# A change to a kernel

A Trainium2 kernel in raw Bass. Each change is traced through the code before it is run; then its result is given, and at the end why.

## The inputs

From the reference program:

~~~python
kernel_name = 'mk_conv_preact_d4_conv_nchw64_r2_d1e8b8'
~~~

The reference program's inputs, by name, type and shape:

~~~text
x: float32 [32, 32, 32, 32]
L0_conv_Wg: float32 [32, 8]
L0_conv_bg: float32 [8]
L0_conv_Wexp: float32 [8, 32, 32, 3, 3]
L0_conv_bexp: float32 [8, 32]
L1_conv_w_route: float32 [4, 32]
L1_conv_b_route: float32 [4]
L1_conv_w_experts: float32 [4, 32, 32, 3, 3]
L2_conv_codebook: float32 [512, 32]
L3_conv_w_grid: float32 [18, 32]
L3_conv_b_grid: float32 [18]
L3_conv_w_conv: float32 [32, 32, 3, 3]
~~~

## The kernel

This version passes the check below. Parts that the changes do not touch are left out, as marked.

~~~python
from contextlib import ExitStack
import numpy as np
import concourse.bass as bass
from concourse import mybir
ALU = mybir.AluOpType
ACT = mybir.ActivationFunctionType
AX = mybir.AxisListType
# ... lines 8 to 13 stand in the diff
GROUPS = B // IMG
P = IMG * C
# ... lines 16 to 26 left out
G1 = W + 2
TAPS = 9
CODES = 512
CCH = CODES // 128
TILES = PIX // 128
CORN = 4
TROWS = 9 * 128
XP3 = TROWS + G1 + 2
ROW = TAPS * CORN * C
TC = TAPS * C
# ... lines 37 to 42 stand in the diff
def build(nc, A, out):
    ctx = ExitStack()
    with ctx:
        def sb(name, shape, dt=F32):
            return ctx.enter_context(nc.sbuf_tensor(name, shape, dt))
        def bank(name):
            return ctx.enter_context(nc.psum_tensor(name, [128, 512], F32))
        def sem(name):
            return ctx.enter_context(nc.semaphore(name))
        ident = sb("ident_sb", [128, 128])
# ... lines 53 to 59 stand in the diff
        bexp = sb("bexp_sb", [128, 2])
        wg = sb("wg_sb", [3 * C, E0])
        bg = sb("bg_sb", [PATCHES, IMG, E0])
# ... lines 63 to 72 stand in the diff
        xres = sb("xres", [128, PIX])
        xfin = sb("xfin", [128, PIX])
        xlast = sb("xlast", [128, PIX])
# ... lines 76 to 79 left out
        nr = sb("nr", [128, 4])
# ... lines 81 to 92 stand in the diff
        rt_t = sb("rt_t", [IMG * E0, PATCHES])
# ... lines 94 to 99 left out
        xp1 = sb("xp1", [128, G1 * G1])
        sm1 = sb("sm1", [128, 4, E1])
# ... lines 102 to 108 stand in the diff
        xp3 = sb("xp3", [128, XP3])
        NK = IMG * TILES * TAPS
        pos = sb("pos", [128, 2, IMG, TILES * TAPS])
# ... lines 112 to 114 left out
        idx = sb("idx_sb", [128, IMG, TILES, TAPS])
        wq = sb("wq", [128, IMG, TILES, TAPS * CORN])
        idx_slot = sb("idx_slot", [128, TILES, TAPS], U32)
# ... lines 118 to 128 stand in the diff
        loaded = sem("loaded")
        zeroed = sem("zeroed")
        sq_ready = sem("sq_ready")
        norms_ready = sem("norms_ready")
# ... lines 133 to 162 left out
        score_done = sem("score_done")
        onehot_ready = sem("onehot_ready")
# ... lines 165 to 181 stand in the diff
        conv3_done = sem("conv3_done")
        fin_ready = sem("fin_ready")
        stored = sem("stored")
# ... lines 185 to 204 stand in the diff
            for dst, src in (
                (ident[:], A["ident"]), (pick[:], A["pick_expert"]), (sume[:], A["sum_experts"]),
                (same[:], A["same_image"]), (rank[:], A["first_rank"]), (grid[:], A["grid"]),
                (w0[:], A["Wexp"]), (bexp[:], A["bexp"]), (bg[:], A["bg"].partition_broadcast(PATCHES)),
            ):
                sp.dma_start(dst, src).then_inc(loaded, 16)
            sp.wait_ge(zeroed, 1)
            for i in range(IMG):
                r = slice(C * i, C * (i + 1))
                sp.dma_start(wgrid[r, 2 * TAPS * i:2 * TAPS * (i + 1)], A["w_grid"]).then_inc(loaded, 16)
            sp.dma_start(wg[2 * C:3 * C, :], A["Wg"]).then_inc(loaded, 16)
            def load_x(g):
# ... lines 217 to 225 stand in the diff
                sp.sem_inc(sp_passed, 1)
                sp.dma_start(win_dram.rearrange("i (c n) s -> (i c) (n s)", c=C),
                             win.rearrange("p n s -> p (n s)")).then_inc(win_out, 16)
                sp.wait_ge(win_out, 16 * (g + 1))
                sp.sem_inc(sp_passed, 1)
                sp.wait_ge(tabled[IMG - 1], 16 * g)
                sp.sem_inc(sp_passed, 1)
                for i in range(IMG):
                    for dy in range(3):
                        n = CUT if dy == 2 else CUT - 1
                        sp.dma_start(xs0[C * dy:C * (dy + 1), i, :, 0:n],
                                     win_dram[i].rearrange("(p c) s -> c p s", c=C)[:, :, dy * WIN:dy * WIN + n]
                                     ).then_inc(xs0_loaded, 16)
                sp.wait_ge(yc_done, NV * (g + 1) + AHEAD)
                sp.wait_ge(y_in, 16 * g)
                for i in range(IMG):
                    sp.dma_start(y_dram[i].rearrange("(p c) s -> c p s", c=C),
                                 yc[C * i:C * (i + 1), :].rearrange("c (p s) -> c p s", s=PS * PS)
# ... lines 244 to 296 stand in the diff
                r = slice(C * i, C * (i + 1))
                act.dma_start(wmix[r], A["w_mix"]).then_inc(loaded, 16)
# ... lines 299 to 306 stand in the diff
                act.dma_start(wc[0:n, r, :], A["w_conv"][128 * r:128 * r + n, :]).then_inc(loaded, 16)
            act.wait_ge(loaded, LOADS)
# ... lines 309 to 321 stand in the diff
                    for i in range(IMG):
                        n = IMG * (NV * g + v) + i
                        for h in range(2):
                            act.wait_ge(conv0_done, 2 * n + h + 1)
                            if h == 0:
# ... lines 327 to 398 stand in the diff
                for h in range(2):
                    dve.bn_stats(stats[:, h, :], src[:, h * 512:(h + 1) * 512])
# ... lines 401 to 403 left out
                dve.tensor_scalar(ve[:], mv[:, 1:2], EPS, None, ALU.add).then_inc(var_ready, 1)
# ... lines 405 to 412 left out
                dve.drain()
# ... lines 414 to 432 stand in the diff
                dve.drain()
# ... lines 434 to 442 left out
                dve.tensor_reduce(win[:, :, WIN * WIN].rearrange("p (v h) -> p v h", h=NV),
                                  bass.AP(a.tensor, a.offset, [a.ap[0], [PS * NV, NV], [1, NV], [NV, WIN]]),
                                  AX.X, ALU.add)
# ... lines 446 to 451 stand in the diff
                dve.drain()
# ... lines 453 to 456 left out
                dve.tensor_tensor(lg[:, 1], lg[:, 0], per_image(mx[:, 0]), ALU.subtract).then_inc(diff_ready, 1)
# ... lines 458 to 469 left out
                dve.tensor_tensor(lg[:, 5], lg[:, 4], per_image(mx[:, 1]), ALU.mult).then_inc(route_ready, 1)
                dve.wait_ge(route_t, g + 1)
                dve.tensor_copy(rt_t[:], P0[0:IMG * E0, 64:64 + PATCHES]).then_inc(route_t_sb, 1)
                dve.wait_ge(route_b, g + 1)
                dve.tensor_copy(rtb[:], P1[:, 0:2 * IMG * PATCHES].rearrange("p (k n) -> p k n", n=PATCHES)
# ... lines 475 to 480 stand in the diff
                        e = ex0[:, i % 2].rearrange("p h (n s) -> p h n s", s=PS * PS)
# ... lines 482 to 495 stand in the diff
                dve.tensor_reduce(sm1[:, 0, 0:1], grid1, AX.XY, ALU.add)
                dve.drain()
                dve.tensor_scalar(sm1[:, 3, :], wroute[:], sm1[:, 0, 0:1], 1.0 / PIX, ALU.mult, ALU.mult
                                  ).then_inc(pooled, 1)
                dve.wait_ge(rlog_ready, g + 1)
                dve.tensor_tensor(sm1[:, 1, :], P0[:, 0:E1], broute[:], ALU.add).then_inc(z_ready, 1)
                dve.wait_ge(ez_ready, g + 1)
                dve.tensor_scalar(sm1[:, 2, :], sm1[:, 2, :], 1.0, None, ALU.add)
                dve.drain()
                dve.reciprocal(sm1[:, 0, :], sm1[:, 2, :])
                dve.drain()
                dve.tensor_scalar(mix[:], wmix[:, 0, :], sm1[:, 0, 0:1], None, ALU.mult)
                for e in range(1, E1):
                    dve.drain()
                    dve.scalar_tensor_tensor(out=mix[:], in0=wmix[:, e, :], scalar=sm1[:, 0, e:e + 1], in1=mix[:],
                                             op0=ALU.mult, op1=ALU.add)
                dve.drain()
# ... lines 513 to 548 stand in the diff
                ht = TILES // 2
                for h in range(2):
                    for a in range(2):
                        src = PP[h][:, 0:ht * IMG * 2 * TAPS].rearrange(
# ... lines 553 to 560 stand in the diff
                                      grid[:, a:a + 1, :].broadcast_to([128, IMG, TILES * TAPS]), ALU.add)
# ... lines 562 to 588 left out
                for q in range(CORN):
                    wy = (far if q // 2 else over)[:, 1]
                    wx = (far if q % 2 else over)[:, 0]
                    dve.tensor_tensor(wq[:].rearrange("p i t (k q) -> p (i t k) q", q=CORN)[:, :, q], wx, wy, ALU.mult)
                dve.drain()
# ... lines 594 to 646 stand in the diff
                    m = pe.matmul(P0[0:PATCHES, E0 * i:E0 * (i + 1)], xs0[2 * C:3 * C, i, :, CUT - 1],
# ... lines 648 to 650 left out
                pe.sem_inc(pe_passed, 1)
                pe.transpose(P0[0:IMG * E0, 64:64 + PATCHES], lg[:, 5].rearrange("p i e -> p (i e)"),
                             ident[0:PATCHES, 0:PATCHES]).then_inc(route_t, 1)
                pe.wait_ge(route_t_sb, g + 1)
                pe.wait_ge(cells_sb, 3 * IMG * g)
# ... lines 656 to 659 left out
                pe.sem_inc(pe_passed, 1)
                def conv(v, i):
                    n = IMG * (NV * g + v) + i
                    pe.wait_ge(relu_done, 2 * (n - 1) + AHEAD)
# ... lines 664 to 670 left out
                def add_up(v, i):
                    n = IMG * (NV * g + v) + i
                    pe.wait_ge(gated, n + 1)
                    if i == 0:
                        pe.wait_ge(yc_done, NV * g + v + AHEAD)
# ... lines 676 to 679 left out
                with pe.Fori(0, NV) as v:
                    for i in range(IMG):
# ... lines 682 to 689 stand in the diff
                grid1 = xp1[:].rearrange("p (h w) -> p h w", w=G1)
                for h in range(2):
                    for k in range(TAPS):
# ... lines 693 to 747 stand in the diff
                    n = IMG * 2 * TAPS
# ... lines 749 to 778 stand in the diff
    pick = np.zeros((IMG * E0, 2 * IMG, 128), f)
# ... lines 780 to 791 left out
    return {
# ... lines 793 to 796 left out
        "code_iota": np.tile(np.arange(CODES, dtype=f), (128, 1)),
# ... lines 798 to 828 left out
~~~

## The check

Each version is built for the chip and then run in the instruction-level simulator with its race detector on. The run must end, and the outputs must be finite and agree with the reference within bounds. A version can fail by a data race, a semaphore race, a deadlock, NaN or inf, wrong values, a read of memory that it has not written, or a refusal by the build. The simulator fills memory that was never written with NaN and refuses most reads of bytes that still belong to an earlier tile.

## Change 1, to the kernel above

~~~diff
--- before.py
+++ after.py
@@ -8,6 +8,8 @@
 F32 = mybir.dt.float32
 I32 = mybir.dt.int32
 U32 = mybir.dt.uint32
+BF16 = mybir.dt.bfloat16
+F16 = mybir.dt.float16
 B, C, H, W = 32, 32, 32, 32
 PIX = H * W
 IMG = 4
@@ -37,6 +39,7 @@
 EPS = 1e-5
 AHEAD = 3
 STORED_AHEAD = 16 * (IMG + 1)
+PARTS = 3
 INPUTS = ["x", "Wg", "bg", "Wexp", "bexp", "w_route", "b_route", "w_mix", "codebook", "codebook_t",
           "w_grid", "b_grid", "w_conv", "ident", "pick_expert", "sum_experts", "same_image",
           "code_iota", "first_rank", "grid"]
@@ -53,7 +56,7 @@
         pick = sb("pick_sb", [IMG * E0, 2 * IMG, 128])
         sume = sb("sume_sb", [128, C])
         same = sb("same_sb", [128, 128])
-        iota = sb("iota_sb", [128, CODES])
+        iota = sb("iota_sb", [128, CODES], F16)
         rank = sb("rank_sb", [PATCHES, IMG, E0])
         grid = sb("grid_sb", [128, 2, TILES * TAPS])
         w0 = sb("w0", [3 * C, 3, 2, 128])
@@ -63,10 +66,10 @@
         wmix = sb("wmix", [128, E1, TC])
         wroute = sb("wroute", [128, E1])
         broute = sb("broute", [128, E1])
-        cb2 = sb("cb2", [C + 1, CODES])
-        cbsq = sb("cbsq", [C, CODES])
+        cb2 = sb("cb2", [128, CODES])
         negone = sb("negone", [C, 1])
-        codes = sb("codes", [128, CCH, C])
+        codes = sb("codes", [128, CCH * C])
+        codes_b = sb("codes_b", [128, PARTS, CCH * C], BF16)
         wgrid = sb("wgrid", [128, IMG * 2 * TAPS])
         bgrid = sb("bgrid", [128, 2 * TAPS])
         wc = sb("wc", [128, 3, C])
@@ -81,12 +84,12 @@
         xp0 = sb("xp0", [128, G0 * G0])
         arena = sb("arena", [128, IMG * PATCHES * CUT])
         xs0 = arena[0:3 * C, :].rearrange("p (i n s) -> p i n s", i=IMG, s=CUT)
-        onehot = arena[:, 0:2 * CODES].rearrange("p (b n) -> p b n", b=2)
-        onehot_t = arena[:, 2 * CODES:4 * CODES].rearrange("p (b n) -> p b n", b=2)
-        o3 = 4 * CODES
-        xs3 = arena[:, o3:o3 + 2 * TROWS].rearrange("p (b n) -> p b n", b=2)
-        o3 += 2 * TROWS
-        cells = arena[:, o3:o3 + TROWS]
+        xs3 = arena[:, 0:2 * TROWS].rearrange("p (b n) -> p b n", b=2)
+        cells = arena[:, 2 * TROWS:3 * TROWS]
+        cbsq = arena[0:C, 0:CODES]
+        iota_f = arena[:, CODES:2 * CODES]
+        qx = arena[:, 0:PIX].rearrange("p (t c) -> p t c", c=128)
+        codes_rest = arena[:, 2 * CODES:2 * CODES + CCH * C]
         rowsum = sb("rowsum", [128, G0, NV])
         lg = sb("lg", [PATCHES, 6, IMG, E0])
         mx = sb("mx", [PATCHES, 3, IMG])
@@ -102,7 +105,10 @@
         mix = sb("mix", [128, TC])
         bd1 = sb("bd1", [128, TAPS, 128])
         xn2 = sb("xn2", [128, PIX])
-        xs2 = sb("xs2", [C + 1, 2, 128])
+        xs2 = sb("xs2", [128, IMG, 128])
+        onehot = sb("onehot", [128, 2, CODES], BF16)
+        onehot_t = sb("onehot_t", [128, 2, CODES], BF16)
+        ident_b = sb("ident_b", [128, 128], BF16)
         top = sb("top", [128, 2, 8])
         code = sb("code", [128, 2, 8], U32)
         q2 = sb("q2", [128, PIX])
@@ -118,11 +124,12 @@
         w_slot = sb("w_slot", [128, TILES, TAPS * CORN])
         ring = sb("ring", [128, TILES, ROW])
         pair = sb("pair", [128, TAPS, 2, C])
-        samp = sb("samp", [128, 2, TC])
-        samp_t = sb("samp_t", [128, 3, 256])
+        samp = sb("samp", [128, TC])
+        samp_t = sb("samp_t", [128, 3, 128])
         fin = sb("fin", [128, PIX])
-        P0, P1, P2, P3, P4, PT, PT2, PO = [bank(f"bank{n}") for n in range(8)]
-        PP = [P0, P1, P2, P3]
+        P0, P1, P2, P3, P4, P5, PT, PO = [bank(f"bank{n}") for n in range(8)]
+        PP = [P0, P1, P2, P3, P4]
+        SCORES = [P0, P1, P3, P5]
         win_dram = nc.dram_tensor("windows", [IMG, C * PATCHES, WROW], F32).ap()
         y_dram = nc.dram_tensor("y_patches", [IMG, C * PATCHES, PS * PS], F32).ap()
         table = [nc.dram_tensor(f"cells_{i}", [TROWS, CORN * C], F32).ap() for i in range(IMG)]
@@ -165,17 +172,18 @@
         turned = sem("turned")
         turned_sb = sem("turned_sb")
         q_done = sem("q_done")
-        q_sb = sem("q_sb")
+        qx_ready = sem("qx_ready")
+        qx_turned = sem("qx_turned")
         xn3_ready = sem("xn3_ready")
         flat3_ready = sem("flat3_ready")
         off_done = sem("off_done")
-        off_read = sem("off_read")
-        xs3_loaded = sem("xs3_loaded")
+        xs3_loaded = [sem("xs3_loaded_even"), sem("xs3_loaded_odd")]
         cells_t = sem("cells_t")
         cells_sb = sem("cells_sb")
         tabled = [sem(f"tabled{i}") for i in range(IMG)]
         granted = sem("granted")
-        gathered = [sem(f"gathered{t}") for t in range(TILES)]
+        gathered = [sem("gathered_even"), sem("gathered_odd")]
+        tile_ready = sem("tile_ready")
         samp_ready = sem("samp_ready")
         samp_turned = sem("samp_turned")
         samp_sb = sem("samp_sb")
@@ -185,20 +193,15 @@
         pe_passed, dve_passed = sem("pe_passed"), sem("dve_passed")
         pool_passed, sp_passed = sem("pool_passed"), sem("sp_passed")
         block = ctx.enter_context(nc.Block())
-        def schedule(eng, front, late, back):
-            for part in front:
-                part(0)
-            late(0)
+        def schedule(eng, front, tile, end):
+            front(0, lambda *a: None, lambda i: None)
             with eng.Fori(0, GROUPS - 1) as g:
-                for i in range(IMG):
-                    back(g, i, stage=True)
-                    if i < IMG - 1:
-                        front[i](g + 1)
-                late(g + 1)
+                front(g + 1, lambda i, t, *a: tile(g, i, t, *a), lambda i: end(g, i))
             for i in range(IMG):
-                back(GROUPS - 1, i, stage=i < IMG - 1)
-        def view0(t, i, v):
-            pass
+                tile(GROUPS - 1, i, 0)
+                with eng.Fori(1, TILES) as t:
+                    tile(GROUPS - 1, i, t)
+                end(GROUPS - 1, i)
         @block.sync
         def _(sp):
             sp.sem_inc(stored, STORED_AHEAD)
@@ -217,9 +220,8 @@
                 sp.wait_ge(x3_ready, g)
                 sp.dma_start(xres[:], A["x"].rearrange("(g p) n -> g p n", p=P)[bass.ds(g, 1)]
                              .rearrange("g p n -> (g p) n")).then_inc(x_loaded, 16)
-            def front0(g):
-                if isinstance(g, int):
-                    load_x(g)
+            def front(g, tile, end):
+                load_x(g)
                 sp.wait_ge(win_ready, g + 1)
                 sp.sem_inc(sp_passed, 1)
                 sp.wait_ge(xs0_loaded, 16 * 3 * IMG * g)
@@ -244,53 +246,63 @@
                                  ).then_inc(y_out, 16)
                 sp.wait_ge(y_out, 16 * IMG * (g + 1))
                 sp.dma_start(yb[:], y_dram.rearrange("i (c n) s -> (i c) (n s)", c=C)).then_inc(y_in, 16)
-            def front1(g):
+                end(0)
+                end(1)
+                def shift(i):
+                    if i >= 2:
+                        sp.wait_ge(cells_t, IMG * g + i - 1)
+                    for q in range(CORN):
+                        f = (q // 2) * G1 + q % 2
+                        sp.dma_start(xs3[C * q:C * (q + 1), i % 2, :],
+                                     xp3[C * i:C * (i + 1), f:f + TROWS]).then_inc(xs3_loaded[i % 2], 16)
+                def write_table(i):
+                    sp.wait_ge(cells_sb, 3 * (IMG * g + i + 1))
+                    sp.sem_inc(sp_passed, 1)
+                    if not isinstance(g, int):
+                        sp.wait_ge(samp_ready, TILES * (IMG * (g - 1) + i + 1))
+                        sp.sem_inc(sp_passed, 1)
+                    sp.dma_start(table[i].rearrange("(n p) c -> p n c", p=128),
+                                 cells.rearrange("p (n c) -> p n c", c=128)).then_inc(tabled[i], 16)
+                sp.wait_ge(xn3_ready, g + 1)
+                shift(0)
+                shift(1)
+                for i in range(IMG):
+                    write_table(i)
+                    if i + 2 < IMG:
+                        shift(i + 2)
+                    if i == 0:
+                        end(2)
+                end(3)
+            def tile(g, i, t):
                 pass
-            def write_table(g, i):
-                sp.wait_ge(xn3_ready, g + 1)
-                if i >= 2:
-                    sp.wait_ge(cells_t, IMG * g + i - 1)
-                for q in range(CORN):
-                    f = (q // 2) * G1 + q % 2
-                    sp.dma_start(xs3[C * q:C * (q + 1), i % 2, :],
-                                 xp3[C * i:C * (i + 1), f:f + TROWS]).then_inc(xs3_loaded, 16)
-                sp.wait_ge(cells_sb, 3 * (IMG * g + i + 1))
-                sp.sem_inc(sp_passed, 1)
-                if isinstance(g, int):
-                    assert g == 0
-                else:
-                    sp.wait_ge(samp_ready, TILES * (IMG * (g - 1) + i + 1))
-                    sp.sem_inc(sp_passed, 1)
-                sp.dma_start(table[i].rearrange("(n p) c -> p n c", p=128),
-                             cells.rearrange("p (n c) -> p n c", c=128)).then_inc(tabled[i], 16)
-            def front2(g):
-                for i in range(IMG - 1):
-                    write_table(g, i)
-            def late(g):
-                write_table(g, IMG - 1)
-            def back(g, i, stage):
-                if i == 0 and not isinstance(g, int):
-                    load_x(g + 1)
-                sp.wait_ge(fin_ready, TILES // 2 * (IMG * g + i + 1) + AHEAD)
+            def end(g, i):
+                sp.wait_ge(fin_ready, TILES * (IMG * g + i + 1))
                 sp.wait_ge(stored, 16 * (IMG * g + i) + STORED_AHEAD)
                 rows = A["out"].rearrange("(n p) m -> n p m", p=C)
                 sp.dma_start(rows[bass.ds(IMG * g + i, 1)].rearrange("n p m -> (n p) m"),
                              fin[C * i:C * (i + 1), :]).then_inc(stored, 16)
-            schedule(sp, [front0, front1, front2], late, back)
+            schedule(sp, front, tile, end)
             sp.wait_ge(stored, 16 * B + STORED_AHEAD)
         @block.gpsimd
         def _(pool):
+            def seen(n):
+                pool.wait_ge(gathered[n % 2], 16 * TAPS * (TILES * IMG // 2 * g + n // 2 + 1))
+                pool.sem_inc(tile_ready, 1)
             with pool.Fori(0, GROUPS) as g:
                 for i in range(IMG):
                     pool.wait_ge(tabled[i], 16 * (g + 1))
                     for t in range(TILES):
-                        pool.wait_ge(granted, IMG * TILES * g + TILES * i + t + 1)
+                        n = TILES * i + t
+                        pool.wait_ge(granted, IMG * TILES * g + n + 1)
                         pool.sem_inc(pool_passed, 1)
                         for k in range(TAPS):
                             pool.indirect_dma_start(
                                 ring[:, t, CORN * C * k:CORN * C * (k + 1)], None, table[i],
                                 bass.IndirectOffsetOnAxis(ap=idx_slot[:, t, k:k + 1], axis=0),
-                            ).then_inc(gathered[t], 16)
+                            ).then_inc(gathered[t % 2], 16)
+                        if n > 0:
+                            seen(n - 1)
+                seen(IMG * TILES - 1)
         @block.scalar
         def _(act):
             for i in range(IMG):
@@ -299,8 +311,9 @@
                 act.dma_start(wroute[r], A["w_route"]).then_inc(loaded, 16)
             act.dma_start(broute[:], A["b_route"].partition_broadcast(128)).then_inc(loaded, 16)
             act.dma_start(cb2[0:C, :], A["codebook_t"]).then_inc(loaded, 16)
-            act.dma_start(codes[:], A["codebook"].rearrange("(k p) c -> p k c", p=128)).then_inc(loaded, 16)
-            act.dma_start(iota[:], A["code_iota"]).then_inc(loaded, 16)
+            act.dma_start(codes[:].rearrange("p (k c) -> p k c", c=C),
+                          A["codebook"].rearrange("(k p) c -> p k c", p=128)).then_inc(loaded, 16)
+            act.dma_start(iota_f, A["code_iota"]).then_inc(loaded, 16)
             act.dma_start(bgrid[:], A["b_grid"].partition_broadcast(128)).then_inc(loaded, 16)
             for r in range(3):
                 n = min(128, TC - 128 * r)
@@ -309,13 +322,14 @@
             act.sem_inc(relu_done, AHEAD)
             act.sem_inc(turned_sb, AHEAD)
             act.sem_inc(yc_done, AHEAD)
-            act.sem_inc(q_sb, AHEAD)
-            act.sem_inc(samp_sb, AHEAD)
             def root(g, n):
                 act.wait_ge(var_ready, 4 * g + n + 1)
                 act.activation(sd[:], ve[:], ACT.Sqrt).then_inc(sd_ready, 1)
-            def front0(g):
+            def front(g, tile, end):
+                tile(0, 0)
                 root(g, 0)
+                tile(0, 1)
+                tile(0, 2)
                 act.wait_ge(diff_ready, g + 1)
                 act.activation(lg[:, 2], lg[:, 1], ACT.Exp).then_inc(exp_ready, 1)
                 def row(v):
@@ -327,72 +341,83 @@
                                 act.wait_ge(sum0_done, n - 1 + AHEAD)
                             act.activation(ex0[:, i % 2, h, :], PP[2 * (i % 2) + h][:, 0:ROWN], ACT.Relu,
                                            bias=bexp[:, h:h + 1]).then_inc(relu_done, 1)
+                        if i == 1:
+                            tile(0, v + 3)
                     act.wait_ge(sum0_done, IMG * (NV * g + v + 1) + AHEAD)
                     act.wait_ge(win_out, 16 * (g + 1))
                     act.copy(yc[:, bass.ds(v * ROWN, ROWN)], P4[:, 0:ROWN]).then_inc(yc_done, 1)
                 with act.Fori(0, NV) as v:
                     row(v)
-            def front1(g):
+                for t in range(TILES // 2):
+                    tile(1, t)
                 root(g, 1)
                 act.wait_ge(z_ready, g + 1)
                 act.activation(sm1[:, 2, :], sm1[:, 1, :], ACT.Exp, scale=-1.0).then_inc(ez_ready, 1)
+                for t in range(TILES // 2, TILES):
+                    tile(1, t)
                 root(g, 2)
                 act.wait_ge(xn2_ready, g + 1)
                 def stage(t, i):
                     n = IMG * (TILES * g + t) + i
-                    act.wait_ge(score_done, n - 1 + AHEAD)
-                    act.copy(xs2[0:C, i % 2, :], xn2[C * i:C * (i + 1), bass.ds(128 * t, 128)]
+                    act.wait_ge(score_done, n - 3 + AHEAD)
+                    act.copy(xs2[0:C, i, :], xn2[C * i:C * (i + 1), bass.ds(128 * t, 128)]
                              ).then_inc(staged2, 1)
                 def turn(t, i):
                     n = IMG * (TILES * g + t) + i
                     act.wait_ge(turned, n + 1 + AHEAD)
                     act.wait_ge(q_done, n - 1 + AHEAD)
-                    act.copy(onehot_t[:, i % 2, :], PP[2 + i % 2][:, :]).then_inc(turned_sb, 1)
-                def out_q(t):
+                    act.copy(onehot_t[:, i % 2, :], P2[:, :]).then_inc(turned_sb, 1)
+                def codes_out(t):
                     act.wait_ge(q_done, IMG * (TILES * g + t + 1) + AHEAD)
-                    act.copy(q2[:, bass.ds(128 * t, 128)], P4[:, 0:128]).then_inc(q_sb, 1)
-                stage(0, 0)
-                stage(0, 1)
-                def body(t, last):
+                    act.copy(qx[:, bass.ds(t, 1), :].rearrange("p a c -> p (a c)"), P4[:, 0:128]).then_inc(qx_ready, 1)
+                def body(t, first, last):
                     for i in range(IMG):
-                        if i + 2 < IMG:
-                            stage(t, i + 2)
+                        if i == 0:
+                            stage(t, IMG - 1)
                         elif not last:
-                            stage(t + 1, i + 2 - IMG)
+                            stage(t + 1, i - 1)
                         turn(t, i)
-                    out_q(t)
-                with act.Fori(0, TILES - 1) as t:
-                    body(t, False)
-                body(TILES - 1, True)
-            def cells_copy(g, i):
-                n = IMG * g + i
-                for b in range(3):
-                    act.wait_ge(cells_t, n + 1)
-                    if b == 0:
-                        if i > 0:
-                            act.wait_ge(tabled[i - 1], 16 * (g + 1))
-                        else:
-                            act.wait_ge(tabled[IMG - 1], 16 * g)
-                    m = 512 if b < 2 else 128
-                    act.copy(cells[:, 512 * b:512 * b + m], PP[1 + b][:, 0:m]).then_inc(cells_sb, 1)
-            def front2(g):
+                        if i == 1:
+                            tile(2, t)
+                            if not first:
+                                codes_out(t - 1)
+                for i in range(IMG - 1):
+                    stage(0, i)
+                body(0, True, False)
+                with act.Fori(1, TILES - 1) as t:
+                    body(t, False, False)
+                body(TILES - 1, False, True)
+                codes_out(TILES - 1)
                 root(g, 3)
                 act.wait_ge(xn3_ready, g + 1)
                 act.copy(xn2[:].rearrange("p (h w) -> p h w", w=W),
                          xp3[:, 0:G1 * G1].rearrange("p (h w) -> p h w", w=G1)[:, 1:H + 1, 1:W + 1]
                          ).then_inc(flat3_ready, 1)
-                for i in range(IMG - 1):
-                    cells_copy(g, i)
-            def late(g):
-                cells_copy(g, IMG - 1)
-            def back(g, i, stage):
-                with act.Fori(0, TILES // 2) as p:
-                    n = TILES // 2 * (IMG * g + i) + p
-                    act.wait_ge(samp_turned, 2 * n + 2 + AHEAD)
-                    act.wait_ge(conv3_done, n + AHEAD)
-                    act.copy(samp_t[:, 0:2, :], PT[:, :].rearrange("p (r n) -> p r n", r=2)).then_inc(samp_sb, 1)
-                    act.copy(samp_t[0:C, 2, :], PT2[0:C, 0:256]).then_inc(samp_sb, 1)
-            schedule(act, [front0, front1, front2], late, back)
+                def cells_copy(i):
+                    for b in range(3):
+                        act.wait_ge(cells_t, IMG * g + i + 1)
+                        if b == 0:
+                            if i > 0:
+                                act.wait_ge(tabled[i - 1], 16 * (g + 1))
+                            else:
+                                act.wait_ge(tabled[IMG - 1], 16 * g)
+                        m = 512 if b < 2 else 128
+                        act.copy(cells[:, 512 * b:512 * b + m], PP[2 + b][:, 0:m]).then_inc(cells_sb, 1)
+                cells_copy(0)
+                cells_copy(1)
+                for t in range(TILES):
+                    tile(3, t)
+                    if t in (2, 5):
+                        cells_copy(2 if t == 2 else 3)
+            def tile(g, i, t):
+                n = TILES * (IMG * g + i) + t
+                act.wait_ge(samp_turned, n + 1)
+                act.wait_ge(conv3_done, n)
+                act.copy(samp_t[:, 0:2, :], PT[:, 0:256].rearrange("p (r n) -> p r n", r=2)).then_inc(samp_sb, 1)
+                act.copy(samp_t[0:C, 2, :], PT[0:C, 256:384]).then_inc(samp_sb, 1)
+            def end(g, i):
+                pass
+            schedule(act, front, tile, end)
         @block.vector
         def _(dve):
             def norm(g, n, src, dst):
@@ -414,19 +439,28 @@
                 return dve.tensor_scalar(dst, src if len(dst.shape) == 2 else src.rearrange("p (h w) -> p h w", w=W),
                                          mv[:, 0:1], nr[:, 3:4], ALU.subtract, ALU.mult)
             dve.sem_inc(onehot_ready, AHEAD)
-            dve.sem_inc(fin_ready, AHEAD)
-            for t in (wgrid, xp0, xp1, xp3, bd1):
-                dve.memset(t[:], 0.0)
+            for t in (wgrid[:], xp0[:], xp1[:], xp3[:], bd1[:], xs2[:], cb2[C:2 * C, :], cb2[2 * C:, :]):
+                dve.memset(t, 0.0)
+            dve.drain()
             dve.memset(xs2[C:C + 1, :, :], 1.0)
             dve.memset(negone[:], -1.0)
             dve.drain()
             dve.sem_inc(zeroed, 1)
             dve.wait_ge(loaded, LOADS)
-            dve.tensor_tensor(cbsq[:], cb2[0:C, :], cb2[0:C, :], ALU.mult).then_inc(sq_ready, 1)
+            dve.tensor_copy(iota[:], iota_f)
+            dve.tensor_copy(ident_b[:], ident[:])
+            for k in range(PARTS):
+                dve.tensor_copy(codes_b[:, k, :], codes[:] if k == 0 else codes_rest)
+                dve.drain()
+                if k < PARTS - 1:
+                    dve.tensor_tensor(codes_rest, codes[:] if k == 0 else codes_rest, codes_b[:, k, :], ALU.subtract)
+                    dve.drain()
+            dve.tensor_tensor(cbsq, cb2[0:C, :], cb2[0:C, :], ALU.mult).then_inc(sq_ready, 1)
             dve.wait_ge(norms_ready, 1)
             dve.tensor_copy(cb2[C:C + 1, :], P0[C:C + 1, :])
             dve.tensor_scalar(cb2[0:C, :], cb2[0:C, :], 2.0, None, ALU.mult)
-            def front0(g):
+            def front(g, tile, end):
+                tile(0, 0)
                 dve.wait_ge(x_loaded, 16 * (g + 1))
                 grid0 = xp0[:].rearrange("p (h w) -> p h w", w=G0)
                 norm(g, 0, xres[:], grid0[:, 1:H + 1, 1:W + 1])
@@ -446,6 +480,8 @@
                 dve.drain()
                 dve.tensor_scalar(win[:, :, WIN * WIN], win[:, :, WIN * WIN], 1.0 / (WIN * WIN), None, ALU.mult
                                   ).then_inc(win_ready, 1)
+                tile(0, 1)
+                tile(0, 2)
                 dve.wait_ge(logit_ready, g + 1)
                 dve.tensor_tensor(lg[:, 0], P0[0:PATCHES, 0:IMG * E0].rearrange("p (i e) -> p i e", i=IMG),
                                   bg[:], ALU.add)
@@ -475,6 +511,7 @@
                                 ).then_inc(route_ready, 1)
                 dve.drain()
                 with dve.Fori(0, NV) as v:
+                    tile(0, v + 3, "samples")
                     for i in range(IMG):
                         n = IMG * (NV * g + v) + i
                         dve.wait_ge(relu_done, 2 * (n + 1) + AHEAD)
@@ -482,14 +519,16 @@
                         r = rtb[:, 2 * i:2 * i + 2, bass.ds(NV * v, NV)].unsqueeze(3)
                         dve.tensor_tensor(e, e, r.broadcast_to([128, 2, NV, PS * PS]), ALU.mult
                                           ).then_inc(gated, 1)
+                    tile(0, v + 3, "sum")
+                end(0)
+                for t in range(TILES // 2):
+                    tile(1, t)
                 dve.wait_ge(y_in, 16 * (g + 1))
                 for v in range(H // PS):
                     x = xres[:, PS * W * v:PS * W * (v + 1)].rearrange("p (r h q) -> p r h q", r=PS, q=PS)
                     y = yb[:, ROWN * v:ROWN * v + PS * PS * (W // PS)].rearrange("p (h r q) -> p r h q", r=PS, q=PS)
                     dve.tensor_tensor(x, x, y, ALU.add)
                 dve.drain()
-            def front1(g):
-                dve.wait_ge(off_done, g)
                 grid1 = xp1[:].rearrange("p (h w) -> p h w", w=G1)[:, 1:H + 1, 1:W + 1]
                 norm(g, 1, xres[:], grid1)
                 dve.drain()
@@ -513,36 +552,47 @@
                 for i in range(IMG):
                     r = slice(C * i, C * (i + 1))
                     dve.tensor_copy(bd1[r, :, r], mix[r, :].rearrange("p (k o) -> p k o", o=C)).then_inc(bd_ready, 1)
+                for t in range(TILES // 2, TILES):
+                    tile(1, t)
                 for h in range(2):
                     dve.wait_ge(conv1_done, 2 * g + h + 1)
                     x = xres[:, 512 * h:512 * (h + 1)]
                     dve.tensor_tensor(x, x, PP[1 + h][:, :], ALU.add).then_inc(x2_ready, 1)
-                dve.drain()
+                end(1)
+                dve.drain()
+                dve.wait_ge(off_done, g)
                 norm(g, 2, xres[:], xn2[:]).then_inc(xn2_ready, 1)
                 def unit(t, i):
                     n = IMG * (TILES * g + t) + i
                     dve.wait_ge(score_done, n + 1 + AHEAD)
                     dve.sem_inc(dve_passed, 1)
-                    dve.max(top[:, i % 2, :], PP[i % 2][:, :])
+                    dve.max(top[:, i % 2, :], SCORES[i][:, :])
                     dve.drain()
-                    dve.max_index(code[:, i % 2, :], top[:, i % 2, :], PP[i % 2][:, :])
+                    dve.max_index(code[:, i % 2, :], top[:, i % 2, :], SCORES[i][:, :])
                     dve.drain()
                     dve.wait_ge(turned, n - 1 + AHEAD)
                     dve.tensor_scalar(onehot[:, i % 2, :], iota[:], code[:, i % 2, 0:1], None, ALU.is_equal
                                       ).then_inc(onehot_ready, 1)
-                with dve.Fori(0, TILES) as t:
+                def units(t):
+                    tile(2, t, "samples")
                     for i in range(IMG):
                         unit(t, i)
-            def front2(g):
-                dve.wait_ge(q_sb, TILES * (g + 1) + AHEAD)
-                dve.tensor_tensor(q2[:], q2[:], xn2[:], ALU.subtract)
+                    tile(2, t, "sum")
+                units(0)
+                with dve.Fori(1, TILES) as t:
+                    units(t)
+                end(2)
+                for h in range(2):
+                    c = slice(512 * h, 512 * (h + 1))
+                    dve.wait_ge(qx_turned, 2 * g + h + 1)
+                    dve.tensor_tensor(q2[:, c], PP[h][:, :], xn2[:, c], ALU.subtract)
                 dve.tensor_copy(xlast[P - C:P, :], xfin[P - C:P, :]) if not isinstance(g, int) else None
                 dve.drain()
                 dve.tensor_tensor(q2[:], q2[:], xn2[:], ALU.add)
                 dve.drain()
                 dve.tensor_tensor(xfin[:], xres[:], q2[:], ALU.add).then_inc(x3_ready, 1)
                 dve.drain()
-                dve.wait_ge(xs3_loaded, 16 * CORN * IMG * g)
+                dve.wait_ge(xs3_loaded[1], 16 * CORN * IMG // 2 * g)
                 norm(g, 3, xfin[:], xp3[:, 0:G1 * G1].rearrange("p (h w) -> p h w", w=G1)[:, 1:H + 1, 1:W + 1]
                      ).then_inc(xn3_ready, 1)
                 dve.wait_ge(off_done, g + 1)
@@ -553,8 +603,7 @@
                             "p (t i k a) -> p a i t k", t=ht, i=IMG, a=2)[:, a]
                         dst = pos[:, a].rearrange("p i (t k) -> p i t k", k=TAPS)[:, :, ht * h:ht * (h + 1), :]
                         b = bgrid[:].rearrange("p (k a) -> p a k", a=2)[:, a].unsqueeze(1).unsqueeze(1)
-                        dve.tensor_tensor(dst, src, b.broadcast_to([128, IMG, ht, TAPS]), ALU.add
-                                          ).then_inc(off_read, 1)
+                        dve.tensor_tensor(dst, src, b.broadcast_to([128, IMG, ht, TAPS]), ALU.add)
                 dve.drain()
                 for a in range(2):
                     dve.tensor_tensor(pos[:, a], pos[:, a],
@@ -594,53 +643,55 @@
                 if isinstance(g, int):
                     for t in range(TILES):
                         stage_slot(0, t)
+                for t in range(TILES):
+                    tile(3, t)
+                end(3)
             def stage_slot(i, t):
-                dve.tensor_copy(w_slot[:, t, :], wq[:, i, t, :])
-                dve.tensor_scalar(idx_slot[:, t, :], idx[:, i, t, :], float(G1 + 1), None, ALU.add
-                                  ).then_inc(granted, 1)
-            def late(g):
-                pass
-            def back(g, i, stage):
-                def residual(p):
-                    n = TILES // 2 * (IMG * g + i) + p
-                    dve.wait_ge(conv3_done, n + 1 + AHEAD)
-                    if p == 0:
-                        dve.wait_ge(stored, 16 * (IMG * (g - 1) + i + 1) + STORED_AHEAD)
-                    src = xlast if i == IMG - 1 and not (isinstance(g, int)) else xfin
-                    r = slice(C * i, C * (i + 1))
-                    c = slice(256 * p, 256 * (p + 1))
-                    dve.tensor_tensor(fin[r, c], src[r, c], PO[r, 0:256], ALU.add).then_inc(fin_ready, 1)
-                for t in range(TILES):
+                dve.tensor_copy(w_slot[:, bass.ds(t, 1), :], wq[:, i, bass.ds(t, 1), :])
+                dve.tensor_scalar(idx_slot[:, bass.ds(t, 1), :], idx[:, i, bass.ds(t, 1), :], float(G1 + 1), None,
+                                  ALU.add).then_inc(granted, 1)
+            def residual(g, i, t):
+                dve.wait_ge(conv3_done, TILES * (IMG * g + i) + t + 1)
+                src = xlast if i == IMG - 1 and not isinstance(g, int) else xfin
+                r = slice(C * i, C * (i + 1))
+                dve.tensor_tensor(fin[r, bass.ds(128 * t, 128)], src[r, bass.ds(128 * t, 128)], PO[r, 0:128],
+                                  ALU.add).then_inc(fin_ready, 1)
+            def tile(g, i, t, part="both"):
+                if part != "sum":
                     n = TILES * (IMG * g + i) + t
-                    dve.wait_ge(gathered[t], 16 * TAPS * (IMG * g + i + 1))
-                    s = ring[:, t, :].rearrange("p (n c) -> p n c", c=C)
-                    w = w_slot[:, t, :].unsqueeze(2).broadcast_to([128, TAPS * CORN, C])
-                    dve.tensor_tensor(s, s, w, ALU.mult)
+                    dve.wait_ge(tile_ready, n + 1)
+                    s = ring[:, bass.ds(t, 1), :].rearrange("p a (n c) -> p (a n) c", c=C)
+                    w = w_slot[:, bass.ds(t, 1), :].rearrange("p a n -> p (a n)").unsqueeze(2)
+                    dve.tensor_tensor(s, s, w.broadcast_to([128, TAPS * CORN, C]), ALU.mult)
                     dve.drain()
-                    s = ring[:, t, :].rearrange("p (k y n) -> p k y n", k=TAPS, y=2)
+                    s = ring[:, bass.ds(t, 1), :].rearrange("p a (k y n) -> p (a k) y n", k=TAPS, y=2)
                     dve.tensor_tensor(pair[:].rearrange("p k x c -> p k (x c)"), s[:, :, 0], s[:, :, 1], ALU.add)
                     dve.drain()
-                    if stage:
+                    if not (isinstance(g, int) and i == IMG - 1):
                         stage_slot((i + 1) % IMG, t)
-                    dve.wait_ge(samp_turned, n - 1 + AHEAD)
-                    dve.tensor_tensor(samp[:, t % 2, :].rearrange("p (k c) -> p k c", c=C), pair[:, :, 0], pair[:, :, 1],
+                    dve.wait_ge(samp_turned, n)
+                    dve.tensor_tensor(samp[:].rearrange("p (k c) -> p k c", c=C), pair[:, :, 0], pair[:, :, 1],
                                       ALU.add).then_inc(samp_ready, 1)
-                    dve.drain()
-                    if t % 2 and t > 1:
-                        residual(t // 2 - 1)
-                residual(TILES // 2 - 1)
-            schedule(dve, [front0, front1, front2], late, back)
+                if part != "samples":
+                    if isinstance(t, int) and t == 0:
+                        dve.wait_ge(stored, 16 * (IMG * (g - 1) + i + 1) + STORED_AHEAD)
+                        dve.sem_inc(dve_passed, 1)
+                    else:
+                        residual(g, i, t - 1)
+            def end(g, i):
+                residual(g, i, TILES - 1)
+            schedule(dve, front, tile, end)
         @block.tensor
         def _(pe):
             pe.sem_inc(sum0_done, AHEAD)
             pe.sem_inc(score_done, AHEAD)
             pe.sem_inc(q_done, AHEAD)
             pe.sem_inc(turned, AHEAD)
-            pe.sem_inc(samp_turned, AHEAD)
-            pe.sem_inc(conv3_done, AHEAD)
             pe.wait_ge(sq_ready, 1)
-            pe.matmul(P0[C:C + 1, :], negone[:], cbsq[:], start=True, stop=True).then_inc(norms_ready, 1)
-            def front0(g):
+            pe.matmul(P0[C:C + 1, :], negone[:], cbsq, start=True, stop=True).then_inc(norms_ready, 1)
+            def front(g, tile, end):
+                for t in range(3):
+                    tile(0, t)
                 pe.wait_ge(xs0_loaded, 16 * 3 * IMG * (g + 1))
                 pe.sem_inc(pe_passed, 1)
                 for i in range(IMG):
@@ -682,8 +733,12 @@
                         conv(v, i)
                         if i:
                             add_up(v, i - 1)
+                        if i == 1:
+                            tile(0, v + 3)
                     add_up(v, IMG - 1)
-            def front1(g):
+                end(0)
+                for t in range(TILES // 2):
+                    tile(1, t)
                 pe.wait_ge(pooled, g + 1)
                 pe.matmul(P0[:, 0:E1], same[:], sm1[:, 3, :], start=True, stop=True).then_inc(rlog_ready, 1)
                 pe.wait_ge(bd_ready, IMG * (g + 1))
@@ -693,55 +748,59 @@
                         y = H // 2 * h + k // 3
                         m = pe.matmul(PP[1 + h][:, :], bd1[:, k, :], grid1[:, y:y + H // 2, k % 3:k % 3 + W],
                                       start=(k == 0), stop=(k == TAPS - 1))
+                        if k == TAPS // 2:
+                            tile(1, TILES // 2 + 2 * h)
                     m.then_inc(conv1_done, 1)
+                    tile(1, TILES // 2 + 2 * h + 1)
+                end(1)
                 pe.wait_ge(x2_ready, 2 * (g + 1))
                 def scores(t, i):
                     n = IMG * (TILES * g + t) + i
                     pe.wait_ge(staged2, n + 1)
-                    pe.wait_ge(onehot_ready, n - 1 + AHEAD)
-                    pe.matmul(PP[i % 2][:, :], xs2[:, i % 2, :], cb2[:], start=True, stop=True).then_inc(score_done, 1)
+                    pe.wait_ge(onehot_ready, n - 3 + AHEAD)
+                    pe.matmul(SCORES[i][:, :], xs2[:, i, :], cb2[:], start=True, stop=True).then_inc(score_done, 1)
                 def turn(t, i):
                     n = IMG * (TILES * g + t) + i
                     pe.wait_ge(onehot_ready, n + 1 + AHEAD)
-                    pe.wait_ge(turned_sb, n - 1 + AHEAD)
+                    pe.wait_ge(turned_sb, n + AHEAD)
                     for c in range(CCH):
-                        m = pe.transpose(PP[2 + i % 2][:, 128 * c:128 * (c + 1)],
-                                         onehot[:, i % 2, 128 * c:128 * (c + 1)], ident[:])
+                        m = pe.matmul(P2[:, 128 * c:128 * (c + 1)], onehot[:, i % 2, 128 * c:128 * (c + 1)],
+                                      ident_b[:], start=True, stop=True)
                     m.then_inc(turned, 1)
                 def pick_code(t, i):
                     n = IMG * (TILES * g + t) + i
                     pe.wait_ge(turned_sb, n + 1 + AHEAD)
                     if i == 0:
-                        pe.wait_ge(q_sb, TILES * g + t + AHEAD)
+                        pe.wait_ge(qx_ready, TILES * g + t)
                     for c in range(CCH):
-                        m = pe.matmul(P4[C * i:C * (i + 1), 0:128], codes[:, c, :],
-                                      onehot_t[:, i % 2, 128 * c:128 * (c + 1)],
-                                      start=(c == 0), stop=(c == CCH - 1))
+                        for k in range(PARTS):
+                            m = pe.matmul(P4[:, C * i:C * (i + 1)], onehot_t[:, i % 2, 128 * c:128 * (c + 1)],
+                                          codes_b[:, k, C * c:C * (c + 1)],
+                                          start=(c == 0 and k == 0), stop=(c == CCH - 1 and k == PARTS - 1))
                     m.then_inc(q_done, 1)
                 def body(t, first):
                     for i in range(IMG):
                         scores(t, i)
-                        if i > 0 or not first:
-                            turn(t if i else t - 1, (i - 1) % IMG)
-                        if i > 1 or not first:
-                            pick_code(t if i > 1 else t - 1, (i - 2) % IMG)
+                        if i >= 2 or not first:
+                            turn(t if i >= 2 else t - 1, (i - 2) % IMG)
+                        if i >= 3 or not first:
+                            pick_code(t if i >= 3 else t - 1, (i - 3) % IMG)
+                        if i == 1:
+                            tile(2, t)
                 body(0, True)
                 with pe.Fori(1, TILES) as t:
                     body(t, False)
+                turn(TILES - 1, IMG - 2)
+                pick_code(TILES - 1, IMG - 3)
                 turn(TILES - 1, IMG - 1)
                 pick_code(TILES - 1, IMG - 2)
                 pick_code(TILES - 1, IMG - 1)
-            def table_t(g, i):
-                n = IMG * g + i
-                pe.wait_ge(xs3_loaded, 16 * CORN * (n + 1))
-                if i == 0:
-                    pe.wait_ge(off_read, 4 * (g + 1))
-                pe.wait_ge(cells_sb, 3 * n)
-                for c in range(TROWS // 128):
-                    m = pe.transpose(PP[1 + c // 4][:, 128 * (c % 4):128 * (c % 4 + 1)],
-                                     xs3[:, i % 2, 128 * c:128 * (c + 1)], ident[:])
-                m.then_inc(cells_t, 1)
-            def front2(g):
+                pe.wait_ge(qx_ready, TILES * (g + 1))
+                for t in range(TILES):
+                    m = pe.transpose(PP[t // 4][:, 128 * (t % 4):128 * (t % 4 + 1)], qx[:, t, :], ident[:])
+                    if t % 4 == 3:
+                        m.then_inc(qx_turned, 1)
+                end(2)
                 pe.wait_ge(flat3_ready, g + 1)
                 ht = TILES // 2
                 for t in range(TILES):
@@ -749,30 +808,40 @@
                     m = pe.matmul(PP[t // ht][:, n * (t % ht):n * (t % ht + 1)],
                                   xn2[:, 128 * t:128 * (t + 1)], wgrid[:], start=True, stop=True)
                 m.then_inc(off_done, 1)
-                for i in range(IMG - 1):
-                    table_t(g, i)
-            def late(g):
-                table_t(g, IMG - 1)
-            def back(g, i, stage):
-                with pe.Fori(0, TILES // 2) as p:
-                    n = TILES // 2 * (IMG * g + i) + p
-                    for j in range(2):
-                        pe.wait_ge(samp_ready, 2 * n + j + 1)
-                        if j == 0:
-                            pe.wait_ge(samp_sb, 2 * n + AHEAD)
-                        for r in range(2):
-                            pe.transpose(PT[:, 256 * r + 128 * j:256 * r + 128 * (j + 1)],
-                                         samp[:, j, 128 * r:128 * (r + 1)], ident[:])
-                        pe.transpose(PT2[0:C, 128 * j:128 * (j + 1)], samp[:, j, 256:TC], ident[:]
-                                     ).then_inc(samp_turned, 1)
-                    pe.wait_ge(samp_sb, 2 * (n + 1) + AHEAD)
-                    pe.wait_ge(fin_ready, n + AHEAD)
-                    for r in range(3):
-                        k = min(128, TC - 128 * r)
-                        m = pe.matmul(PO[C * i:C * (i + 1), 0:256], wc[0:k, r, :], samp_t[0:k, r, :],
-                                      start=(r == 0), stop=(r == 2))
-                    m.then_inc(conv3_done, 1)
-            schedule(pe, [front0, front1, front2], late, back)
+                def table_t(i):
+                    pe.wait_ge(xs3_loaded[i % 2], 16 * CORN * (IMG // 2 * g + i // 2 + 1))
+                    pe.wait_ge(cells_sb, 3 * (IMG * g + i))
+                    for c in range(TROWS // 128):
+                        m = pe.transpose(PP[2 + c // 4][:, 128 * (c % 4):128 * (c % 4 + 1)],
+                                         xs3[:, i % 2, 128 * c:128 * (c + 1)], ident[:])
+                    m.then_inc(cells_t, 1)
+                table_t(0)
+                table_t(1)
+                for t in range(TILES):
+                    tile(3, t)
+                    if t in (2, 5):
+                        table_t(2 if t == 2 else 3)
+                end(3)
+            def convolve(g, i, t):
+                n = TILES * (IMG * g + i) + t
+                pe.wait_ge(samp_sb, 2 * (n + 1))
+                pe.wait_ge(fin_ready, n)
+                for r in range(3):
+                    k = min(128, TC - 128 * r)
+                    m = pe.matmul(PO[C * i:C * (i + 1), 0:128], wc[0:k, r, :], samp_t[0:k, r, :],
+                                  start=(r == 0), stop=(r == 2))
+                m.then_inc(conv3_done, 1)
+            def tile(g, i, t):
+                if not (isinstance(t, int) and t == 0):
+                    convolve(g, i, t - 1)
+                pe.wait_ge(samp_ready, TILES * (IMG * g + i) + t + 1)
+                for r in range(3):
+                    k = min(128, TC - 128 * r)
+                    m = pe.transpose(PT[0:k, 128 * r:128 * (r + 1)], samp[:, 128 * r:128 * r + k], ident[:])
+                m.then_inc(samp_turned, 1)
+            def end(g, i):
+                convolve(g, i, TILES - 1)
+            schedule(pe, front, tile, end)
 LOADS = 16 * (10 + IMG + 2 * IMG + 5 + 3)
 def constants():
     f = np.float32
~~~

### Trace

1. Hunks in order.
   - Constants BF16, F16, PARTS=3.
   - iota becomes F16; cb2 gets 128 rows; cbsq, iota_f, qx and codes_rest are views of arena; codes_b, ident_b, onehot and onehot_t are bf16.
   - xs3 and cells move inside arena; xs2 gets four slots; samp has one slot; samp_t shrinks.
   - Banks: P5 replaces PT2, and SCORES = P0, P1, P3, P5.
   - Semaphores: qx_ready, qx_turned and tile_ready are new; xs3_loaded is split by parity, and gathered goes from one per tile to two by parity; q_sb and off_read go.
   - schedule now weaves tile(g, i, t) into front(g+1).
   - Sync, gpsimd, scalar, vector and tensor bodies follow that weave.

2. Space and width. onehot pair +4096 B, xs2 +1024, codes_b +768, ident_b +256; iota -1024, cbsq -2048, samp -1152, samp_t -1536. Net is +384 B per partition. The passing arena held 4*512+3*1152 = 5504 columns, and the new layout ends at 3456, so it fits. The total cannot be formed and growth is small.

3. Setup bytes. Are rows 33..127 of cb2 and xs2 written before a K=128 matmul? `xs2[:], cb2[C:2 * C, :], cb2[2 * C:, :]` are memset to 0 with starts 0, 32, 64; a drain precedes the 1.0 at row 32; the cb2[C] copy comes later. The extra products are 0*0. cbsq uses columns 0:512, iota_f 512:1024, codes_rest 1024:1152: disjoint. iota_f is loaded under LOADS (same DMA count). The first xs0 DMA waits win_ready, which the vector queue raises after `norms_ready`. iota 0..511 is exact in fp16.

4. Codebook lookup values. `onehot.T @ ident_b` gives codes by pixels in P2; 0/1 survive bf16. pick_code gives out[pixel, C] with codes_b chunk c, parts k=0..2 summed in fp32; the residual chain has drains between copy and subtract, so the parts rebuild the code closely. Columns C*i of P4 then hold (i c), and the fp32 transpose of qx gives channel rows in PP[t//4], columns 128*(t%4). `start` in the next image's group clears bits, not data, as the Trainium skill's PSUM page states, and groups in P4 follow one another.

5. Slot counts. stage n waits score_done >= n, seed 3, so n-3 scores are done: slot n-4 is free. scores wait onehot_ready n: bank of n-4 has been read. turn waits turned_sb n+3: n copies done, single P2 free. onehot n waits turned count n-1, so n-2 has been read. pick (t,0) waits qx_ready 8g+t, meaning codes_out(t-1) has read P4.

6. Can that pipeline block? Middle trip t: act runs stage(t,3), turn(t,0), stage(t+1,0), turn(t,1), tile(2,t), codes_out(t-1). PE runs scores 0; turn(t-1,2), pick(t-1,1); scores 1, turn(t-1,3), pick(t-1,2), tile; scores 2, turn(t,0), pick(t-1,3); scores 3, turn(t,1), pick(t,0). act turn(t,1) needs pick(t-1,3), issued before turn(t,1). pick(t,0) needs codes_out(t-1), which needs only turn(t,1) and the PE tile, both earlier. DVE unit(t,3) needs turned (t,1), issued in the same body. The last trip drains with codes_out(7) after turn(7,3); PE then waits qx_ready 8(g+1). No cycle.

7. Arena overlap. qx (0:1024) lies over xs0 and xs3. Its writes wait q_done, later on PE than xs0 and older xs3 reads. xs3 DMAs wait xn3_ready, which follows qx_turned. The next xs0 load waits tabled[3] >= 16g and so cells_sb and cells_t. All three reuses are ordered.

8. Gather parity. Could two tiles in flight share a semaphore? Tile n+1 is issued after seen(n-1), which waits all 144*(16g+(n-1)//2+1) of that parity. n=30 is seen after 31 is issued, and seen(31) closes the group before tile 32. Shared counts therefore stay exact. Does seen(7) block on tile 8? Tile 8 needs tabled[1], written in the same group's earlier front, and granted 9, raised by DVE tile 0. No cycle. The ring slot is released after the pair add and a drain; idx_slot is rewritten after its gather landed.

9. Sample pipeline. samp n waits samp_turned n. PE tile n runs convolve(n-1) first, which waits samp_sb 2n, so PT has been read. samp_t waits conv3_done n. PO waits fin_ready n. At t=0 the earlier end() did convolve(7). Seeds of fin_ready, conv3_done, samp_sb and samp_turned went together with their +AHEAD terms.

10. Tile placement. NV must be 5 for v+3 to end at 7. PS*W split as (r h q) and slices by ROWN apart from W//PS point to PS=8, NV=5; the defining line is left out. In row v, PE tile v+3 needs DVE samples(v+3) at the row top, and its convolve(v+2) needs residual(v+1) from row v-1's sum. act reaches its tile after relu 1. In front 0..2, DVE residual(0) needs only PE tile 1. Image 1: tiles 0-3, then 4-7 around conv1 on all three engines; PT and PO do not touch P1/P2.

11. Removed off_read. Offsets stay in P0/P1, cells transposes use P2..P4. P0 is next written after xs0_loaded, hence after DVE's next win_ready. After cells_copy(3) of group 0, PE's tile(0,1) waits samp_sb 2, behind those act reads.

12. xs3 parity. shift(2) follows cells_t of image 0, so even counts do not mix; likewise shift(3). DVE checks only the odd semaphore before rewriting xp3; even loads are ordered through PE table_t(2) and later PE results that DVE waited for. xlast is copied after end(2) and before xfin changes; tile 3 reads it. write_table(3) waits all samp_ready of the previous group, which needs no newer table.

13. idx lifetime: images 1..3 are staged by tiles of images 0..2 before idx is recomputed, and tile 3 stages image 0 of the new group. The last group skips that grant, matching 32*GROUPS.

14. No fault follows from the printed lines. The riskiest access is qx over xs0/xs3, closed by q_done and by `sp.wait_ge(xn3_ready, g + 1)` behind qx_turned. The residual doubt is the left-out NV and the builder's handling of dynamic slices. The forecast is a pass.

Verdict before the run: it passes the check (chance of passing: 80 in 100).

### Result

The version passed the check.

## Why change 1 passed

A near version failed with a semaphore race:

~~~text
SemaphoreRace: PE (I-4282) waits for semaphore $144 xs3_loaded >= 64, which can be met by SP (I-100) (incremented it to 16), SP (I-101) (incremented it to 32), SP (I-102) (incremented it to 48), SP (I-103) (incremented it to 64) and also by SP (I-104) (incremented it to 80), SP (I-105) (incremented it to 96), SP (I-106) (incremented it to 112), SP (I-107) (incremented it to 128): on hardware the wait may pass after either.
~~~

From that version to this one (the hunks that bear on the fault; 5 others are left out):

~~~diff
--- before.py
+++ after.py
@@ -178,5 +178,5 @@
         flat3_ready = sem("flat3_ready")
         off_done = sem("off_done")
-        xs3_loaded = sem("xs3_loaded")
+        xs3_loaded = [sem("xs3_loaded_even"), sem("xs3_loaded_odd")]
         cells_t = sem("cells_t")
         cells_sb = sem("cells_sb")
@@ -255,5 +255,5 @@
                         f = (q // 2) * G1 + q % 2
                         sp.dma_start(xs3[C * q:C * (q + 1), i % 2, :],
-                                     xp3[C * i:C * (i + 1), f:f + TROWS]).then_inc(xs3_loaded, 16)
+                                     xp3[C * i:C * (i + 1), f:f + TROWS]).then_inc(xs3_loaded[i % 2], 16)
                 def write_table(i):
                     sp.wait_ge(cells_sb, 3 * (IMG * g + i + 1))
@@ -591,5 +593,5 @@
                 dve.tensor_tensor(xfin[:], xres[:], q2[:], ALU.add).then_inc(x3_ready, 1)
                 dve.drain()
-                dve.wait_ge(xs3_loaded, 16 * CORN * IMG * g)
+                dve.wait_ge(xs3_loaded[1], 16 * CORN * IMG // 2 * g)
                 norm(g, 3, xfin[:], xp3[:, 0:G1 * G1].rearrange("p (h w) -> p h w", w=G1)[:, 1:H + 1, 1:W + 1]
                      ).then_inc(xn3_ready, 1)
@@ -806,5 +810,5 @@
                 m.then_inc(off_done, 1)
                 def table_t(i):
-                    pe.wait_ge(xs3_loaded, 16 * CORN * (IMG * g + i + 1))
+                    pe.wait_ge(xs3_loaded[i % 2], 16 * CORN * (IMG // 2 * g + i // 2 + 1))
                     pe.wait_ge(cells_sb, 3 * (IMG * g + i))
                     for c in range(TROWS // 128):
~~~

The easiest place to break is the prefetch of `xs3`. `shift(0)` and `shift(1)` issue eight DMAs with no wait between them. In the near version all eight raised one `xs3_loaded`, while PE waited for 64. The message shows SP I-100 to I-103 bringing it to 64 and I-104 to I-107 to 128, so the second image's completions could satisfy the first image's wait.

The line that holds is `.then_inc(xs3_loaded[i % 2], 16)`, with PE waiting for `16 * CORN * (IMG // 2 * g + i // 2 + 1)`. For g = 0 the values are 64 and 128 on the even semaphore (images 0 and 2), and the same on the odd one (1 and 3). Within a parity, `sp.wait_ge(cells_t, IMG * g + i - 1)` holds `shift(2)` and `shift(3)` until PE has transposed images 0 and 1. Across groups, `xn3_ready` follows DVE's wait for 128g on the odd semaphore.

The kernel before the change could use one semaphore, because `write_table` waited for `cells_sb` before the next image's DMAs.

The deciding rule is in the message. The Trainium skill's page on DMA bandwidth and descriptors agrees: two DMAs in flight on one semaphore can meet a wait early, and each in-flight slot needs its own semaphore.

The trace in hindsight. The forecast was right. Step 12 decided it: "shift(2) follows cells_t of image 0, so even counts do not mix". Step 8 applied the same test to `gathered`: `seen(n-1)` runs before tile n+1 of the same parity is issued.

Step 10's "NV must be 5" and its PS=8 are inferences, since the defining lines are left out. Step 2 could not form the full space total. Step 14 ranked `qx` over `xs3` as the riskiest access; the near version's message puts the closer risk at the semaphore split of step 12. The pass settles, for the build and the simulator only, the doubts about NV, dynamic slices and space. A run on a chip: not run.

To carry over. When a change prefetches a second buffer slot by DMA, check that each slot in flight with a wait of its own has its own semaphore, and that within one slot the next DMAs are issued only after the consumer has passed its wait for the previous ones, or after the increments which that wait counts.
